# A change to a kernel

A Trainium2 kernel in raw Bass. Each change is traced through the code before it is run; then its result is given, and at the end why.

## The inputs

From the reference program:

~~~python
kernel_name = 'mk_cond_resid_d4_seqx_r4_29bfe0'
~~~

The reference program's inputs, by name, type and shape:

~~~text
x: float32 [64, 64, 256]
cond_1024: float32 [64, 256]
L0_cond_Wq: float32 [256, 256]
L0_cond_bq: float32 [256]
L0_cond_Wk_is: float32 [256, 256]
L0_cond_bk_is: float32 [256]
L0_cond_Wv_is: float32 [256, 256]
L0_cond_bv_is: float32 [256]
L0_cond_Wg: float32 [256, 1024]
L0_cond_bg: float32 [1024]
L0_cond_Wk_cs: float32 [256, 256]
L0_cond_bk_cs: float32 [256]
L0_cond_Wv_cs: float32 [256, 256]
L0_cond_bv_cs: float32 [256]
L0_cond_Wo_is: float32 [256, 256]
L0_cond_bo_is: float32 [256]
L0_cond_Wo_cs: float32 [256, 256]
L0_cond_bo_cs: float32 [256]
L0_cond_Wgate: float32 [512, 256]
L0_cond_bgate: float32 [256]
L0_cond_W1: float32 [256, 1024]
L0_cond_b1: float32 [1024]
L0_cond_W2: float32 [1024, 256]
L0_cond_b2: float32 [256]
L0_cond_ln1_g: float32 [256]
L0_cond_ln1_b: float32 [256]
L0_cond_ln2_g: float32 [256]
L0_cond_ln2_b: float32 [256]
L0_cond_Wout: float32 [256, 256]
L0_cond_bout: float32 [256]
L1_cond_Wx: float32 [256, 256]
L1_cond_Wh: float32 [256, 256]
L1_cond_b: float32 [256]
L2_cond_Wx: float32 [256, 1024]
L2_cond_Wh: float32 [256, 1024]
L2_cond_b: float32 [1024]
L3_cond_conv_b: float32 [256]
L3_cond_Wp: float32 [256, 128]
L3_cond_bp: float32 [128]
L3_cond_Ws: float32 [256, 64]
L3_cond_bs: float32 [64]
L3_cond_A_log: float32 [64]
L3_cond_dt_log: float32 [64]
L3_cond_Wo: float32 [64, 256]
L3_cond_bo: float32 [256]
~~~

## The kernel

This version passes the check below. Parts that the changes do not touch are left out, as marked.

~~~python
from contextlib import ExitStack
import concourse.bass as bass
from concourse import mybir
ALU = mybir.AluOpType
ACT = mybir.ActivationFunctionType
AX = mybir.AxisListType
F32 = mybir.dt.float32
BF16 = mybir.dt.bfloat16
P = 128
B, T, D = 64, 64, 256
H, DH, NK = 16, 16, 4
KT = D // P
HG = P // DH
CB = 8
CN = CB * T
NCH = B // CB
PAIRS = CB // 2
FF = 4 * D
FT = FF // P
# ... lines 20 to 23 left out
def cond_resid_kernel(nc, a, out):
    ctx = ExitStack()
    with ctx:
        def sem(name):
            return ctx.enter_context(nc.semaphore(name))
        arena = ctx.enter_context(nc.sbuf_tensor("arena", [P, 52800], F32))
        psum = ctx.enter_context(nc.psum_tensor("psum", [P, 8, 512], F32))
        taken = [0]
        def carve(*dims):
            n = 1
            for d in dims:
                n *= d
            v = arena[:, taken[0]:taken[0] + n]
            taken[0] += n
            assert taken[0] <= 52800, taken[0]
            names = "abcd"[:len(dims)]
            if len(dims) == 1:
                return v
            return v.rearrange(f"p ({' '.join(names)}) -> p {' '.join(names)}",
                               **{n: d for n, d in zip(names, dims)})
        ident = carve(P)
        xT_all = carve(KT, T, B)
        phase_start = taken[0]
        overlay = phase_start + (T + B) * D
        wq, wk, wv = carve(KT, D), carve(KT, D), carve(KT, D)
        w_is = carve(KT, 2 * D)
        w_cs = carve(KT, 2 * D)
        w1 = carve(KT, FF)
        w2 = carve(FT, D)
        wout = carve(KT, D)
        cols = carve(40)
# ... lines 55 to 73 stand in the diff
        lnb = carve(PAIRS, D)
        x1_res = carve(PAIRS, D)
        ffT = carve(KT, CN)
        hT = carve(FT, CN)
        xres = carve(KT, CN)
# ... lines 79 to 83 left out
        zT, qT, kT = carve(KT, CN), carve(KT, CN), carve(KT, CN)
        k_bd = carve(KT, HG, CN)
        x2T = hT[:, 4:4 + KT, :]
        wog_is = hT[:, 0:2, 0:D]
        wog_cs = hT[:, 0:2, D:2 * D]
        wgate = hT[:, 2:4, :].rearrange("p a b -> p (a b)").rearrange("p (k n) -> p k n", k=4)
        wg = hT[:, 4:8, :].rearrange("p a b -> p (a b)").rearrange("p (k n) -> p k n", k=KT)
# ... lines 91 to 102 stand in the diff
        NCOLS = 2 * (len(COLS0) - 1) + FT
        bgc = proj3[:, 0, 0:8]
# ... lines 105 to 107 left out
        s_ps = psum[:, 0:2, :]
        pT_ps = psum[:, 0:2, :].rearrange("p a (b n) -> p (a b) n", n=P)
# ... lines 110 to 117 stand in the diff
        ld_first = sem("ld_first")
        ld_cond = sem("ld_cond")
        ld_gate = sem("ld_gate")
# ... lines 121 to 129 stand in the diff
        gt_done = sem("gt_done")
        kcs_ps = sem("kcs_ps")
        kcs_done = sem("kcs_done")
        vcs_ps = sem("vcs_ps")
        vcs_done = sem("vcs_done")
        cst_ps = sem("cst_ps")
        cst_done = sem("cst_done")
        row_ps = sem("row_ps")
        row_done = sem("row_done")
# ... lines 139 to 145 left out
        pv_ps = sem("pv_ps")
        a_ps = sem("a_ps")
# ... lines 148 to 170 left out
        cspt_done = sem("cspt_done")
        ctx_done = sem("ctx_done")
# ... lines 173 to 181 left out
        gelu_done = sem("gelu_done")
        y_done = sem("y_done")
# ... lines 184 to 190 stand in the diff
        rstd1 = sem("rstd1")
        xh1 = sem("xh1")
# ... lines 193 to 201 left out
        def diag_rows(h):
            return slice(h * DH, (h + 1) * DH)
        kp = "(k p) n -> p k n"
        loads = []
        loads.append((wq, a["L0_cond_Wq"].rearrange(kp, p=P)))
        loads.append((wk, a["L0_cond_Wk_is"].rearrange(kp, p=P)))
        loads.append((wv, a["L0_cond_Wv_is"].rearrange(kp, p=P)))
        loads.append((zT, a["xT"].rearrange(kp, p=P)[:, :, 0:CN]))
        loads.append((cols[:, 0:NCOLS], a["cols0"]))
        first_loads, loads = loads, []
        loads.append((condT, a["condT"].rearrange(kp, p=P)))
        loads.append((wg, a["L0_cond_Wg"].rearrange(kp, p=P)))
        loads.append((bgc, a["bg_cols"]))
        loads.append((wvcs, a["L0_cond_Wv_cs"].rearrange(kp, p=P)))
        loads.append((wkcs, a["L0_cond_Wk_cs"].rearrange(kp, p=P)))
# ... lines 217 to 223 stand in the diff
        loads.append((wog_is, a["Wo_isT"].rearrange(kp, p=P)))
        loads.append((wog_cs, a["Wo_csT"].rearrange(kp, p=P)))
        loads.append((wgate, a["L0_cond_Wgate"].rearrange(kp, p=P)))
        gate_loads, loads = loads, []
        loads.append((w1, a["L0_cond_W1"].rearrange(kp, p=P)))
        loads.append((w2, a["L0_cond_W2"].rearrange(kp, p=P)))
        loads.append((wout, a["L0_cond_Wout"].rearrange(kp, p=P)))
        loads.append((ln1_g_row, a["L0_cond_ln1_g"].partition_broadcast(P)))
        loads.append((x1_b_row, a["L0_cond_ln1_b"].partition_broadcast(P)))
        loads.append((x1_res[:, 0, :], a["L0_cond_b2"].partition_broadcast(P)))
        loads.append((bias3[:, 2 * D:3 * D], a["L0_cond_bgate"].partition_broadcast(P)))
        LD_W = 16 * len(loads)
# ... lines 236 to 340 left out
        def sp_tail(sp):
            def load(landed, dst, src):
                sp.dma_start(dst, src).then_inc(landed, 16)
            sp.wait_ge(pv_ps, PAIRS * NCH)
# ... lines 345 to 358 left out
            sp.wait_ge(xout_done, KT * NCH)
# ... lines 360 to 362 left out
            def store(t):
                sp.wait_ge(x3n_done, t + 1)
                apart(sp)
                sp.dma_start(x3_dram[bass.ds(t - 1, 2)].rearrange("o b n -> (o b) n"), x3n).then_inc(st_x3, 16)
                for r in range(2):
                    sp.dma_start(x3r_dram[bass.ds(T - t - r, 1)].rearrange("o b n -> (o b) n"),
                                 x3n[B * r:B * (r + 1)]).then_inc(st_x3r, 16)
# ... lines 370 to 372 left out
            sp.wait_ge(st_x3r, 16 * LATE)
# ... lines 374 to 376 left out
            sp.wait_ge(st_x3, 8 * T)
            sp.wait_ge(st_x3r, 16 * T)
            load(ld_x3r, x3r[0:T - LATE], x3r_dram[0:T - LATE])
            sp.wait_ge(conv_ps, 16)
# ... lines 381 to 386 left out
            for g in range(8):
                sp.wait_ge(o_done, 2 * (g + 1))
                sp.dma_start(out_tiles[:, tiles(g), :], x3t[:, 4 * g:4 * g + 4, :]
                             ).then_inc(st_out, 16)
            sp.wait_ge(st_out, 16 * 8)
        def pe_tail(pe):
            mm = pe.matmul
# ... lines 394 to 525 left out
        def dve_tail(dve):
            tt = dve.tensor_tensor
            def cell(t):
# ... lines 529 to 531 left out
                tt(fc, ifo[:, 1, :], cc, ALU.mult).then_inc(fc_done, 1)
                dve.wait_ge(g_done, t + 1)
                tt(ig, ifo[:, 0, :], gg, ALU.mult).then_inc(ig_done, 1)
                dve.wait_ge(fc_done, t + 1)
                dve.wait_ge(ig_done, t + 1)
                tt(cc, fc, ig, ALU.add).then_inc(c_done, 1)
# ... lines 538 to 542 left out
            def layer1_out(t, r):
# ... lines 544 to 546 left out
                tt(x2s[r], h1T_ps, x1s[r], ALU.add).then_inc(x2_done, 1)
            def hidden(t, r):
                dve.wait_ge(tc_done, t + 1)
                dve.wait_ge(h2t_ps, t)
                tt(h2n, ifo[:, 2, :], tc, ALU.mult).then_inc(h2_done, 1)
# ... lines 552 to 558 left out
                tt(x3s[r], hT_ps, x2s[r], ALU.add).then_inc(x3_done, 1)
# ... lines 560 to 577 left out
            dve.scalar_tensor_tensor(out=cols3[:, 9:11], in0=cols3[:, 3:5], scalar=0.0, in1=cols3[:, 7:9],
                                     op0=ALU.max, op1=ALU.add).then_inc(col3, 1)
            dve.wait_ge(col3, 2)
            tt(cols3[:, 11:12], cols3[:, 9:10], cols3[:, 10:11], ALU.mult).then_inc(col3, 1)
# ... lines 582 to 590 left out
            dve.tensor_scalar(dd, dd, cols3[:, 12:13], None, ALU.mult).then_inc(col3, 1)
# ... lines 592 to 595 left out
            def softplus(j):
                r = j % 2
                dve.wait_ge(ln_done, j + 1)
                dve.scalar_tensor_tensor(out=bt[:, r, :], in0=bt[:, r, :], scalar=0.0, in1=soft[:, r, :], op0=ALU.max,
                                         op1=ALU.add).then_inc(sp_done, 1)
            def drive(j):
                dve.wait_ge(sp_done, j + 1)
                dve.scalar_tensor_tensor(out=u[:, j, :], in0=u[:, j, :], scalar=cols3[:, 10:11], in1=bt[:, j % 2, :],
                                         op0=ALU.mult, op1=ALU.mult).then_inc(v_done, 1)
# ... lines 605 to 610 left out
            def read_out(j):
# ... lines 612 to 614 left out
                tt(y3[:, j % 2, :], st3[:, j % 2, :], ct[:, j % 2, :], ALU.mult).then_inc(yy_done, 1)
            def out_add(m):
                dve.wait_ge(xb_done, m // 4 + 1)
                dve.wait_ge(yo_ps, m + 1)
                rows = x3t[:, 2 * m:2 * m + 2, :].rearrange("p a n -> p (a n)")
                tt(rows, psum[:, 2 + m % 4, :], rows, ALU.add).then_inc(o_done, 1)
            def copy_conv(j, g):
# ... lines 622 to 625 left out
                for k in range(KT):
                    dve.tensor_scalar(
                        cvT[g // 2][:, k, g % 2 * 256:(g % 2 + 1) * 256].rearrange("p (b t) -> p b t", t=T),
                        conv_t[:, :, k, :], cols3[:, 5 + k:6 + k], None, ALU.add).then_inc(cvt_done, 1)
# ... lines 630 to 660 left out
        def act_tail(act):
            ac = act.activation
            def gates(t, r):
# ... lines 664 to 666 left out
                ac(ifo, a2[:, 0:3], ACT.Sigmoid).then_inc(ifo_done, 1)
                ac(gg, a2[:, 3], ACT.Tanh).then_inc(g_done, 1)
            def layer1(t, r):
                act.wait_ge(a1_ps, t + 1)
                act.wait_ge(h1t_ps, t)
                ac(h1n, psum[:, r, 0:P], ACT.Tanh).then_inc(h1_done, 1)
            def cell_tanh(t):
                act.wait_ge(c_done, t + 1)
                ac(tc, cc, ACT.Tanh).then_inc(tc_done, 1)
            def rows(t):
# ... lines 677 to 679 left out
                ac(x3n, psum[:, 6, 0:D], ACT.Copy).then_inc(x3n_done, 2)
# ... lines 681 to 692 left out
            def log_part(dst, src, n0):
                ac(dst, src, ACT.Abs).then_inc(abs_done, 1)
                act.wait_ge(abs_done, n0 + 1)
                ac(dst, dst, ACT.Exp, scale=-1.0).then_inc(ex_done, 1)
# ... lines 697 to 704 left out
            for j in range(4):
# ... lines 706 to 711 left out
                ac(ct[:, r, :], psum[:, 7, :], ACT.Tanh, bias=cols3[:, 2:3]).then_inc(ct_done, 1)
        def pool_tail(pool):
# ... lines 714 to 735 left out
            for q in range(4):
                pool.wait_ge(ld_x3t, 16 * 17)
                pool.tensor_tensor(x3t[:, 8 * q:8 * q + 8, :], x3t[:, 8 * q:8 * q + 8, :],
                                   bo_row.unsqueeze(1).broadcast_to([P, 8, D]), ALU.add
# ... lines 740 to 750 left out
        def _(sp):
            def load(landed, dst, src):
                sp.dma_start(dst, src).then_inc(landed, 16)
            def load_zt(n):
# ... lines 755 to 767 stand in the diff
                sp.wait_ge(kt_done, KT * (c + 1))
                apart(sp)
                sp.wait_ge(scores_ps, PAIRS * c)
                for h in range(HG):
                    sp.dma_start(k_bd[diag_rows(h), :, h, :], kT[diag_rows(h)]).then_inc(ld_kbd, 16)
            for dst, dram in first_loads:
                load(ld_first, dst, dram)
            for dst, dram in cond_loads:
                load(ld_cond, dst, dram)
# ... lines 777 to 789 stand in the diff
                if q is not None:
                    sp.wait_ge(iz_done, PAIRS * q)
                    apart(sp)
                    load(ld_zn, z_nat, a["x_nat"].rearrange("(c i p) n -> c p i n", i=PAIRS, p=P)[q])
# ... lines 794 to 802 stand in the diff
        @block.tensor
        def _(pe):
            mm = pe.matmul
            def condition():
                for jk in range(NK * KT):
                    for k in range(KT):
                        x = mm(psum[:, 6, jk * B:(jk + 1) * B], wg[:, k, jk * P:(jk + 1) * P], condT[:, k, :],
                               start=k == 0, stop=k == 1)
                x.then_inc(gt_ps, 1)
# ... lines 812 to 820 stand in the diff
                    for k in range(KT):
                        x = mm(psum[:, 7, g * 256:(g + 1) * 256], wkcs[:, k, g * P:(g + 1) * P], gtT[:, :, k, :],
                               start=k == 0, stop=k == 1)
# ... lines 824 to 830 stand in the diff
                            x = mm(psum[:, 4 + i, m * D:(m + 1) * D], wt[:, k, m * P:(m + 1) * P], wgate[:, g0 + k, :],
                                   start=k == 0, stop=k == 1)
                x.then_inc(gm_ps, 1)
                for i, (w, b) in enumerate(((w_is, "bv_is"), (w_cs, "bv_cs"))):
                    for m in range(KT):
                        for k in range(KT):
# ... lines 837 to 845 stand in the diff
                        x = mm(psum[:, 7, i * D + k * P:i * D + (k + 1) * P], c_[:, k:k + 1].broadcast_to([P, P]),
                               ident, start=True, stop=True)
                for i, c_ in enumerate((c_is, c_cs)):
                    for k in range(KT):
                        x = mm(psum[:, 6, D:2 * D], c_[:, k:k + 1].broadcast_to([P, P]), wgate[:, 2 * i + k, :],
                               start=i + k == 0, stop=i + k == 2)
                x.then_inc(row_ps, 1)
                pe.wait_ge(pe_w, 2)
            def keys(n, q):
                pe.wait_ge(ld_zt, 16 * n)
                if q is not None:
                    pe.wait_ge(y_done, PAIRS * q + 2)
                else:
                    pe.wait_ge(v0_done, 4 * n)
                    pe.wait_ge(v1_done, 4 * n)
                for g in range(KT):
                    for k in range(KT):
                        x = mm(psum[:, 4 + g, :], wk[:, k, g * P:(g + 1) * P], zT[:, k, :], start=k == 0, stop=k == 1)
                    x.then_inc(kq_ps, 1)
            def queries(n, q):
                if q is not None:
                    pe.wait_ge(y_done, PAIRS * (q + 1))
                else:
                    pe.wait_ge(qt_done, KT * n)
                for g in range(KT):
                    for k in range(KT):
                        x = mm(psum[:, 6 + g, :], wq[:, k, g * P:(g + 1) * P], zT[:, k, :], start=k == 0, stop=k == 1)
                    x.then_inc(kq_ps, 1)
            def values(n):
                for i in range(2):
                    pe.wait_ge(kt_done, KT * n + i + 1)
                    for b in range(2):
                        for k in range(KT):
                            x = mm(psum[:, 4 + i, b * D:(b + 1) * D], zT[:, k, (2 * i + b) * P:(2 * i + b + 1) * P],
                                   wv[:, k, :], start=k == 0, stop=k == 1)
                    x.then_inc(v_ps, 1)
            def scores(c, p):
                if p == 0:
                    pe.wait_ge(qt_done, KT * (c + 1))
                    pe.wait_ge(ld_kbd, 16 * HG * (c + 1))
# ... lines 886 to 888 left out
                pe.wait_ge(cspt_done, 2 * (PAIRS * c + p))
                for g in range(KT):
# ... lines 891 to 893 left out
                    for half in range(2):
                        b = 2 * p + half
                        x = mm(s_ps[half * 64:half * 64 + 64, g, :], qT[:, g, b * T:(b + 1) * T],
                               k_bd[:, g, :, b * T:(b + 1) * T], start=False, stop=True)
                for g in range(KT):
                    for half in range(2):
                        b = 2 * p + half
                        x = mm(cs_ps[half * 64:half * 64 + 64, g * 32:(g + 1) * 32], qT[:, g, b * T:(b + 1) * T],
                               kcs_bd[:, g, :, b * NK:(b + 1) * NK], start=True, stop=True)
                x.then_inc(scores_ps, 1)
            def transposes(c, p):
# ... lines 905 to 908 left out
                pe.wait_ge(cspt_done, 2 * (PAIRS * c + p))
                apart(pe)
                pe.transpose(cspT_ps, cs_e.rearrange("p a b -> p (a b)"), ident).then_inc(pt_ps, 1)
            def pv(c, p):
# ... lines 913 to 935 stand in the diff
                    pe.wait_ge(x2t_done, KT * q)
# ... lines 937 to 939 left out
                bank = 4 + 2 * (i % 2)
# ... lines 941 to 952 stand in the diff
                    for i in range(PAIRS):
                        if k == 0:
                            pe.wait_ge(normalised, PAIRS * q + i + 1)
                        x = pe.transpose(psum[:, bank + k, i * P:(i + 1) * P], lnb[:, i, k * P:(k + 1) * P], ident)
                    x.then_inc(turned, 1)
            def ff_up(q, i):
# ... lines 959 to 965 left out
                for k in range(KT):
                    x = mm(psum[:, 4 + i % 4, :], w1[:, k, i * P:(i + 1) * P], ffT[:, k, :], start=k == 0, stop=k == 1)
                x.then_inc(ff_ps, 1)
            def ff_down(q, i):
                for k in range(FT):
# ... lines 971 to 976 left out
                    x = mm(psum[:, 4 + i, 0:D], hT[:, k, i * P:(i + 1) * P], w2[:, k, :], start=k == 0,
                           stop=k == FT - 1)
                x.then_inc(c_ps, 1)
            def out_proj(q, m):
                pe.wait_ge(x2t_done, KT * (q + 1))
                for k in range(KT):
                    x = mm(psum[:, 6 + m, :], wout[:, k, m * P:(m + 1) * P], x2T[:, k, :], start=k == 0, stop=k == 1)
                x.then_inc(wout_ps, 1)
            def step(c, q, n):
                nq = n if n is not None else NCH
                after = n + 1 if n is not None else NCH
                for p in range(PAIRS):
                    if c is not None:
# ... lines 990 to 1003 stand in the diff
                                project(q, i, nq)
# ... lines 1005 to 1022 left out
                    if q is not None:
                        if p == 0:
                            project(q, 3, nq)
                        if p == 1:
# ... lines 1027 to 1036 stand in the diff
                if q is not None:
                    pe.wait_ge(qt_done, KT * after)
                    pe.wait_ge(y_done, PAIRS * (q + 1))
                    turn(q, xh2, x2t_ps, 6)
            def first():
                pe.wait_ge(ld_first, LD_FIRST)
                keys(0, None)
                queries(0, None)
                values(0)
# ... lines 1046 to 1053 left out
        def values_of(i, half, h2):
            src = psum[64 * half:64 * half + 64, 4 + i, :].rearrange("p (b j h e) -> p b j h e", b=2, h=2, e=DH)
            return v_bd[64 * h2:64 * h2 + 64, 4 * i + half:4 * i + 4:2, :, h2, :], src[:, :, :, h2, :]
        def row_stats(dve, q, i, done, st):
            dve.wait_ge(done, PAIRS * q + i + 1)
            dve.bn_stats(bn6[:, i, :], lnb[:, i, :]).then_inc(st, 1)
        def layer_norm(dve, q, ks):
# ... lines 1061 to 1066 left out
            dve.tensor_scalar(ve, mv[:, :, 1], EPS, None, ALU.add).then_inc(ves, 1)
            dve.wait_ge(rs, q + 1)
            for i in range(PAIRS):
                dve.tensor_scalar(lnb[:, i, :], lnb[:, i, :], mv[:, i, 0:1], rstd[:, i:i + 1], ALU.subtract,
                                  ALU.mult).then_inc(xh, 1)
        @block.vector
        def _(dve):
            tt, ts = dve.tensor_tensor, dve.tensor_scalar
            def setup():
                dve.wait_ge(ld_cond, LD_COND)
                dve.tensor_copy(mask_l[:], ident[:, 0:T]).then_inc(mask_done, 1)
                dve.tensor_copy(mask_r[:], mask_f).then_inc(mask_done, 1)
# ... lines 1079 to 1088 stand in the diff
                       psum[:, 7, g * 256:(g + 1) * 256].rearrange("p (j b) -> p j b", b=B),
                       col("bk_cs", g), None, ALU.add).then_inc(kcs_done, 1)
            def gate_weights():
                dve.wait_ge(gm_ps, 1)
                for i, w in enumerate((w_is, w_cs)):
                    dve.tensor_copy(w[:, :, D:2 * D], psum[:, 4 + i, :].rearrange("p (m n) -> p m n", m=KT)
                                    ).then_inc(pe_w, 1)
                dve.wait_ge(cst_ps, 1)
                tt(c_is, psum[:, 6, 0:2], cols[:, COL["bo_is"]:COL["bo_is"] + 2], ALU.add).then_inc(cst_done, 1)
                tt(c_cs, psum[:, 6, 2:4], cols[:, COL["bo_cs"]:COL["bo_cs"] + 2], ALU.add).then_inc(cst_done, 1)
            def bias_rows():
                dve.wait_ge(ld_w, LD_W)
                tt(x1_b_row, x1_b_row, x1_res[:, 0, :], ALU.add).then_inc(half_done, 1)
                dve.wait_ge(row_ps, 1)
# ... lines 1103 to 1109 stand in the diff
                    dve.wait_ge(kq_ps, 4 * n + 3 + g)
                    ts(qT[:, g, :], psum[:, 6 + g, :], col("bq", g), None, ALU.add).then_inc(qt_done, 1)
                dve.wait_ge(pv_ps, PAIRS * n)
                dve.wait_ge(v_ps, 2 * n + 2)
                for half in range(2):
                    for h2 in range(2):
                        dst, src = values_of(1, half, h2)
                        dve.tensor_copy(dst, src).then_inc(v1_done, 1)
            s3 = s_ps.rearrange("p g (h k) -> p (g h) k", k=T)
            e3 = e.rearrange("p (h k) -> p h k", k=T)
            cs3 = cs_ps.rearrange("p (h j) -> p h j", j=NK)
            def maxima(c, p):
                dve.wait_ge(scores_ps, PAIRS * c + p + 1)
                dve.tensor_reduce(nmax, s3, AX.X, ALU.max).then_inc(nmax_done, 1)
                dve.tensor_reduce(csm, cs3, AX.X, ALU.max).then_inc(csmax_done, 1)
            def shift(c, p):
# ... lines 1126 to 1128 left out
                tt(e3, s3, nmax.unsqueeze(2).broadcast_to([P, H, T]), ALU.subtract).then_inc(sub_done, 1)
                dve.wait_ge(csmax_done, u)
                tt(cs_e, cs3, csm.unsqueeze(2).broadcast_to([P, H, NK]), ALU.subtract).then_inc(cssub_done, 1)
            def sums(c, p):
                u = PAIRS * c + p + 1
                dve.wait_ge(exp_done, u)
                dve.tensor_reduce(rsum, e3, AX.X, ALU.add).then_inc(rsum_done, 1)
                dve.wait_ge(csexp_done, u)
                dve.tensor_reduce(css, cs_e, AX.X, ALU.add).then_inc(cssum_done, 1)
# ... lines 1138 to 1140 left out
                tt(e3, e3, rinv.unsqueeze(2).broadcast_to([P, H, T]), ALU.mult).then_inc(p_done, 1)
# ... lines 1142 to 1144 left out
                tt(cs_e, cs_e, css.unsqueeze(2).broadcast_to([P, H, NK]), ALU.mult).then_inc(csp_done, 1)
            def copy_pT(c, p):
                dve.wait_ge(pt_ps, PAIRS * c + p + 1)
                dve.wait_ge(pv_ps, PAIRS * c + p)
                dve.tensor_copy(pT[:, 0:4, :], pT_ps[:, 0:4, :]).then_inc(pt0_done, 1)
            def add_bias(q, i):
                dve.wait_ge(a_ps, PAIRS * q + i + 1)
                dve.wait_ge(f_done, count(PAIRS * q + i - 1))
                banks = psum[:, 4 + 2 * (i % 2):6 + 2 * (i % 2), :].rearrange("p a n -> p (a n)")
                tt(proj3[:, i % 2], banks[:, 0:3 * D], bias3, ALU.add).then_inc(abias_done, 1)
            def fuse(q, i):
# ... lines 1156 to 1159 left out
                dve.scalar_tensor_tensor(out=x3[:, 1], in0=x3[:, 2], scalar=1.0, in1=x3[:, 1], op0=ALU.add,
                                         op1=ALU.mult).then_inc(gm_done, 1)
# ... lines 1162 to 1165 left out
                dve.scalar_tensor_tensor(out=lnb[:, i, :], in0=x3[:, 1], scalar=0.5, in1=x3[:, 0], op0=ALU.mult,
                                         op1=ALU.add).then_inc(f_done, 1)
# ... lines 1168 to 1172 left out
            def add_ff(q, i):
# ... lines 1174 to 1177 left out
                tt(lnb[:, i, :], psum[:, 4 + i, 0:D], x1_res[:, i, :], ALU.add).then_inc(y_done, 1)
            def residual(q):
                dve.wait_ge(ld_xr, 16 * (q + 1))
                for m in range(KT):
                    dve.wait_ge(wout_ps, KT * q + m + 1)
                    dve.scalar_tensor_tensor(
# ... lines 1184 to 1186 left out
                        op1=ALU.add).then_inc(xout_done, 1)
            def split_biases():
                dve.wait_ge(ld_bias, 32)
                dve.wait_ge(bones, 3)
                for i in range(3):
# ... lines 1192 to 1194 left out
                    if i < 2:
                        dve.tensor_copy(bpart, brow).then_inc(bpart_done, 1)
                        dve.wait_ge(bpart_done, 2 * i + 2)
                        tt(brow, brow, bpart, ALU.subtract).then_inc(brest_done, 1)
            def step(c, q, n):
                for p in range(PAIRS):
# ... lines 1201 to 1213 left out
                    if c is not None:
                        sums(c, p)
# ... lines 1216 to 1222 stand in the diff
                            fuse(q, 0)
                            add_bias(q, 2)
                        if p == 2:
                            add_ff(q, 0)
                        if p == 3:
                            row_stats(dve, q, 0, y_done, st2)
                            row_stats(dve, q, 1, y_done, st2)
                            add_ff(q, 2)
                            row_stats(dve, q, 2, y_done, st2)
# ... lines 1232 to 1237 stand in the diff
                            fuse(q, 1)
                            add_bias(q, 3)
# ... lines 1240 to 1267 left out
        def _(act):
            ac = act.activation
            def keys(n):
                act.wait_ge(ld_kbd, 16 * HG * n)
                for g in range(KT):
                    act.wait_ge(kq_ps, 4 * n + g + 1)
                    ac(kT[:, g, :], psum[:, 4 + g, :], ACT.Identity, bias=col("bk_is", g)).then_inc(kt_done, 1)
            def values(n):
                act.wait_ge(pv_ps, PAIRS * n)
                act.wait_ge(v_ps, 2 * n + 1)
                for half in range(2):
                    for h2 in range(2):
                        dst, src = values_of(0, half, h2)
                        ac(dst, src, ACT.Copy).then_inc(v0_done, 1)
            def exps(c, p):
                u = PAIRS * c + p + 1
                act.wait_ge(sub_done, u)
                ac(e, e, ACT.Exp, scale=SCALE).then_inc(exp_done, 1)
                act.wait_ge(cssub_done, u)
                ac(cs_e, cs_e, ACT.Exp, scale=SCALE).then_inc(csexp_done, 1)
            def copies(c, p):
                u = PAIRS * c + p + 1
                act.wait_ge(pt_ps, u)
                act.wait_ge(pv_ps, count(u - 1))
                ac(pT[:, 4:8, :], pT_ps[:, 4:8, :], ACT.Copy).then_inc(pt1_done, 1)
                if p == 0 and isinstance(c, int) and c == 0:
# ... lines 1294 to 1305 stand in the diff
                ac(g, g, ACT.Tanh, scale=0.5).then_inc(th_done, 1)
            def gelu(q, i):
# ... lines 1308 to 1313 left out
                ac(hT[:, i, :], psum[:, 4 + i % 4, :], ACT.Gelu, bias=cols[:, c0:c0 + 1]
                   ).then_inc(gelu_done, 1)
            def step(c, q, n):
# ... lines 1317 to 1324 stand in the diff
                            gate(q, 1)
                        if p == 1:
                            for i in range(4):
                                gelu(q, i)
                        if p == 2:
                            for i in range(5, 8):
# ... lines 1331 to 1336 stand in the diff
                            gate(q, 3)
                        if p == 1:
                            gelu(q, 4)
                    if n is not None and q is not None and p == 3:
# ... lines 1341 to 1346 stand in the diff
                act.wait_ge(half_done, 2)
                act.wait_ge(ld_first, LD_FIRST)
                keys(0)
                values(0)
# ... lines 1351 to 1353 left out
        def _(pool):
            tt = pool.tensor_tensor
            def spread_cond(c):
                pool.wait_ge(scores_ps, PAIRS * c)
                for g in range(KT):
# ... lines 1359 to 1368 stand in the diff
                pool.memset(ones, 1.0).then_inc(bones, 1)
# ... lines 1370 to 1379 left out
            def mix(q, i):
# ... lines 1381 to 1383 left out
                tt(x3[:, 1], x3[:, 1], x3[:, 0], ALU.subtract).then_inc(dd_done, 1)
# ... lines 1385 to 1387 left out
                tt(x3[:, 0], x3[:, 0], z_nat[:, i, :], ALU.add).then_inc(iz_done, 1)
            def tail(q, p):
                if p == 0:
# ... lines 1391 to 1393 left out
                    tt(rstd, ve, neg_half, ALU.pow).then_inc(rstd1, 1)
# ... lines 1395 to 1404 left out
                if p == 3:
                    pool.wait_ge(ve2, q + 1)
                    tt(rstd, ve, neg_half, ALU.pow).then_inc(rstd2, 1)
            def first():
                pool.memset(k_bd, 0.0).then_inc(zero_done, 1)
                pool.memset(cs_pT, 0.0).then_inc(zero_done, 1)
# ... lines 1411 to 1454 left out
~~~

## The check

Each version is built for the chip and then run in the instruction-level simulator with its race detector on. The run must end, and the outputs must be finite and agree with the reference within bounds. A version can fail by a data race, a semaphore race, a deadlock, NaN or inf, wrong values, a read of memory that it has not written, or a refusal by the build. The simulator fills memory that was never written with NaN and refuses most reads of bytes that still belong to an earlier tile. The race detector takes semaphore waits and drains, with what follows from them, as order. Queue order serves between TensorE's matmuls and transposes, except in the row-tile case below; on another engine it does not order a compute instruction's write after an earlier compute instruction's read, whatever the distance. It also counts as data races, when nothing orders them, two engines on one PSUM bank and 32-partition quadrant, reads included; two matmuls from different row tiles of one tiling mode into one bank and quadrant; and two Pool instructions in which different Q7 cores both read or both write the same 16 partitions, the cores being counted from each operand's start partition. A wait on an engine's compute instruction covers its earlier compute instructions. Most reads of SBUF or PSUM bytes last written under another tensor's name are refused, padding included.

## Change 1, to the kernel above

~~~diff
--- before.py
+++ after.py
@@ -55,19 +55,17 @@
         bias3 = carve(3 * D)
         ln1_g_row, x1_b_row = carve(D), carve(D)
         hmask = carve(HG)
-        vmask = carve(D)
+        par = carve(2)
         neg_half = carve(PAIRS)
         kcsT = carve(KT, B, NK)
         kcs_bd = carve(KT, HG, CB * NK)
-        vcs_rep = carve(PAIRS, D)
-        vcs_bd = carve(PAIRS, D)
+        vw = carve(PAIRS, 2 * D)
         v_bd = carve(CB, H // 2, 2, DH)
         e = carve(2 * 512)
         pT = carve(2 * PAIRS, P)
-        contexts = carve(2 * KT, CN)
-        ctxT, csxT = contexts[:, 0:KT], contexts[:, KT:2 * KT]
+        ctxT = carve(KT, CN)
         cs_e = carve(H, NK)
-        cs_pT = carve(P)
+        cs_pT = carve(PAIRS, P)
         stats = carve(5 * H)
         proj3 = carve(2, 3 * D)
         z_nat = carve(PAIRS, D)
@@ -91,12 +89,13 @@
         wkcs, wvcs = (xres[:, k, :].rearrange("p (k n) -> p k n", k=KT) for k in range(2))
         condT = z_nat[:, 0, 0:KT * B].rearrange("p (k n) -> p k n", k=KT)
         gtT = z_nat[:, 1:3, :].rearrange("p a b -> p (a b)").rearrange("p (j k b) -> p j k b", j=NK, k=KT)
-        vcs_nat = lnb[0:B]
+        vcsT = lnb.rearrange("p a b -> p (a b)").rearrange("p (h g m n) -> p h g m n", h=2, g=KT, m=2)
+        vw_stage = hT.rearrange("p (s r) n -> p s r n", s=2)
         mask_f = x1_res[:, 1, 0:T]
         c_is, c_cs = cols[:, 32:34], cols[:, 34:36]
         mask_l = ctx.enter_context(nc.sbuf_tensor("mask_l", [P, T], BF16))
         mask_r = ctx.enter_context(nc.sbuf_tensor("mask_r", [P, T], BF16))
-        vcs_dram = nc.dram_tensor("vcs_dram", (NK, B, D), F32, kind="Internal").ap()
+        vw_dram = nc.dram_tensor("vw_dram", (H * NK, B, 2 * D), F32, kind="Internal").ap()
         x3_dram = nc.dram_tensor("x3_dram", (T, B, D), F32, kind="Internal").ap()
         x3r_dram = nc.dram_tensor("x3r_dram", (T, B, D), F32, kind="Internal").ap()
         COL = {name: 2 * i for i, name in enumerate(COLS0)}
@@ -110,8 +109,6 @@
         ctx_ps = psum[:, 2, 0:256].rearrange("p (g n) -> p g n", g=KT)
         cs_ps = psum[:, 3, 0:64]
         cspT_ps = psum[0:64, 3, 64:192]
-        contexts_ps = psum[:, 2, :].rearrange("p (g n) -> p g n", n=P)
-        csx_ps = psum[:, 2, 256:512].rearrange("p (g n) -> p g n", g=KT)
         nmax, rsum, rinv, csm, css = (stats[:, i * H:(i + 1) * H] for i in range(5))
         passed = sem("passed")
         ld_w = sem("ld_w")
@@ -121,9 +118,12 @@
         ld_zt = sem("ld_zt")
         ld_zn = sem("ld_zn")
         ld_xr = sem("ld_xr")
-        ld_vcs = sem("ld_vcs")
+        ld_vw = sem("ld_vw")
         ld_kbd = sem("ld_kbd")
-        st_vcs = sem("st_vcs")
+        st_vw = [sem(f"st_vw_{m}") for m in range(2)]
+        vw_ps = sem("vw_ps")
+        vw_done = [sem(f"vw_done_{e}") for e in range(2)]
+        par_done = sem("par_done")
         pe_w = sem("pe_w")
         gm_ps = sem("gm_ps")
         gt_ps = sem("gt_ps")
@@ -184,7 +184,6 @@
         x2t_done = sem("x2t_done")
         xout_done = sem("xout_done")
         kcsbd_done = sem("kcsbd_done")
-        vcsbd_done = sem("vcsbd_done")
         st1 = sem("st1")
         mv1 = sem("mv1")
         ve1 = sem("ve1")
@@ -217,7 +216,6 @@
         loads.append((mask_f, a["mask"]))
         loads.append((hmask, a["hmask"]))
         loads.append((ident, a["ident"]))
-        loads.append((vmask, a["vmask"]))
         cond_loads, loads = loads, []
         loads.append((w_is[:, :, 0:D], a["L0_cond_Wo_is"].rearrange(kp, p=P)))
         loads.append((w_cs[:, :, 0:D], a["L0_cond_Wo_cs"].rearrange(kp, p=P)))
@@ -755,13 +753,18 @@
                 sp.wait_ge(v_ps, 2 * n)
                 apart(sp)
                 load(ld_zt, zT, a["xT"].rearrange(kp, p=P)[:, :, bass.ds(n * CN, CN)])
-            def load_vcs(c):
+            def store_vw(u):
+                m, g, odd = u // 4, u // 2 % 2, u % 2
+                for e in range(2):
+                    sp.wait_ge(vw_done[e], 2 * (u + 1))
+                dst = vw_dram.rearrange("(g r o j) (m b) n -> m g o j b r n", g=KT, r=4, o=2, m=2)[m, g, odd]
+                for j in range(NK):
+                    sp.dma_start(dst[j], vw_stage[32 * j:32 * j + 32, 1 - u % 2]).then_inc(st_vw[m], 16)
+            def load_vw(c):
                 apart(sp)
-                src = vcs_dram.rearrange("j (i s) n -> s j i n", s=2)[:, :, bass.ds(c * PAIRS, PAIRS), :]
+                src = vw_dram.rearrange("q (i s) n -> s q i n", s=2)[:, :, bass.ds(c * PAIRS, PAIRS), :]
                 for half in range(2):
-                    for j in range(NK):
-                        sp.dma_start(vcs_rep[64 * half + j:64 * half + 64:NK],
-                                     src[half, j].unsqueeze(0).broadcast_to([H, PAIRS, D])).then_inc(ld_vcs, 16)
+                    sp.dma_start(vw[64 * half:64 * half + 64], src[half]).then_inc(ld_vw, 16)
             def spread_k(c):
                 sp.wait_ge(zero_done, 1)
                 apart(sp)
@@ -777,13 +780,15 @@
             spread_k(0)
             for dst, dram in gate_loads:
                 load(ld_gate, dst, dram)
-            sp.wait_ge(vcs_done, NK)
-            sp.dma_start(vcs_dram.rearrange("j b n -> b j n"), vcs_nat).then_inc(st_vcs, 16)
-            sp.wait_ge(st_vcs, 16)
-            load_vcs(0)
             load_zt(1)
             for dst, dram in loads:
                 load(ld_w, dst, dram)
+            for u in range(8):
+                store_vw(u)
+                if u == 5:
+                    sp.wait_ge(st_vw[0], 16 * 16)
+                    load_vw(0)
+            sp.wait_ge(st_vw[1], 16 * 16)
             def step(c, q, n):
                 if n is not None and since(n, 2):
                     load_zt(n)
@@ -794,9 +799,10 @@
                     sp.wait_ge(xout_done, KT * q)
                     apart(sp)
                     load(ld_xr, xres, a["xT"].rearrange(kp, p=P)[:, :, bass.ds(q * CN, CN)])
+                if q is not None and c is not None:
+                    sp.wait_ge(a_ps, PAIRS * (q + 1))
+                    load_vw(c)
                 if n is not None:
-                    sp.wait_ge(vcsbd_done, n)
-                    load_vcs(n)
                     spread_k(n)
             pipeline(sp, lambda: None, step)
             sp_tail(sp)
@@ -812,9 +818,9 @@
                 pe.wait_ge(gt_done, 1)
                 pe.wait_ge(v0_done, 4)
                 pe.wait_ge(v1_done, 4)
-                for j in range(NK):
+                for g in range(KT):
                     for k in range(KT):
-                        x = mm(psum[0:B, 4 + j // 2, (j % 2) * D:(j % 2 + 1) * D], gtT[:, j, k, :], wvcs[:, k, :],
+                        x = mm(psum[:, 4, g * 256:(g + 1) * 256], wvcs[:, k, g * P:(g + 1) * P], gtT[:, :, k, :],
                                start=k == 0, stop=k == 1)
                 x.then_inc(vcs_ps, 1)
                 for g in range(KT):
@@ -824,7 +830,7 @@
                 x.then_inc(kcs_ps, 1)
             def gate_weights():
                 pe.wait_ge(ld_gate, LD_GATE)
-                pe.wait_ge(vcs_done, NK)
+                pe.wait_ge(vcs_done, 4)
                 for i, (wt, g0) in enumerate(((wog_is, 0), (wog_cs, 2))):
                     for m in range(KT):
                         for k in range(KT):
@@ -837,9 +843,22 @@
                             x = mm(psum[:, 6, 2 * i + m:2 * i + m + 1], w[:, k, m * P:(m + 1) * P], col(b, k),
                                    start=k == 0, stop=k == 1)
                 x.then_inc(cst_ps, 1)
+            def fold_values(u):
+                m, g, odd = u // 4, u // 2 % 2, u % 2
+                if u == 0:
+                    pe.wait_ge(pe_w, 2)
+                    pe.wait_ge(cst_done, 2)
+                for e in range(2):
+                    pe.wait_ge(vw_done[e], 2 * u)
+                for r in range(4):
+                    rows = slice(32 * r, 32 * r + 32)
+                    x = mm(psum[:, 4 + r, :], vcsT[rows, odd, g, m, :], w_cs[rows, g, :], start=True, stop=True)
+                x.then_inc(vw_ps, 1)
             def bias_rows():
                 pe.wait_ge(ld_w, LD_W)
                 pe.wait_ge(cst_done, 2)
+                for e in range(2):
+                    pe.wait_ge(vw_done[e], 2)
                 pe.wait_ge(kcs_done, 2)
                 for i, c_ in enumerate((c_is, c_cs)):
                     for k in range(KT):
@@ -913,23 +932,21 @@
                 if p == 0:
                     pe.wait_ge(v0_done, 4 * (c + 1))
                     pe.wait_ge(v1_done, 4 * (c + 1))
-                    pe.wait_ge(vcsbd_done, c + 1)
                 pe.wait_ge(pt0_done, PAIRS * c + p + 1)
                 pe.wait_ge(pt1_done, PAIRS * c + p + 1)
                 pe.wait_ge(ctx_done, PAIRS * c + p)
                 for g in range(KT):
                     for half in range(2):
                         for j in range(4):
-                            mm(ctx_ps[32 * j:32 * j + 32, g, half * 64:half * 64 + 64],
+                            x = mm(ctx_ps[32 * j:32 * j + 32, g, half * 64:half * 64 + 64],
                                v_bd[:, 2 * p + half, 4 * g + j].rearrange("p h e -> p (h e)"),
                                pT[:, 4 * g + j, half * 64:half * 64 + 64], start=True, stop=True)
-                pe.wait_ge(cspt_done, 2 * (PAIRS * c + p + 1))
-                for g in range(KT):
-                    x = mm(csx_ps[:, g, :], vcs_bd[:, p, g * P:(g + 1) * P], cs_pT[:], start=True, stop=True)
                 x.then_inc(pv_ps, 1)
             def project(q, i, nq):
                 if i == 0:
                     pe.wait_ge(ctx_done, PAIRS * (q + 1))
+                    pe.wait_ge(cspt_done, 2 * PAIRS * (q + 1))
+                    pe.wait_ge(ld_vw, 32 * (q + 1))
                     pe.wait_ge(v0_done, 4 * nq)
                     pe.wait_ge(v1_done, 4 * nq)
                 if i == 1:
@@ -941,12 +958,10 @@
                 t = slice(i * P, (i + 1) * P)
                 for k in range(KT):
                     mm(psum[:, bank, 0:D], ctxT[:, k, t], w_is[:, k, 0:D], start=k == 0, stop=k == 1)
-                for k in range(KT):
-                    mm(psum[:, bank, D:2 * D], csxT[:, k, t], w_cs[:, k, 0:D], start=k == 0, stop=k == 1)
+                mm(psum[:, bank, D:2 * D], cs_pT[:, i, :], vw[:, i, 0:D], start=True, stop=True)
                 for k in range(KT):
                     mm(psum[:, bank + 1, 0:D], ctxT[:, k, t], w_is[:, k, D:2 * D], start=k == 0, stop=False)
-                for k in range(KT):
-                    x = mm(psum[:, bank + 1, 0:D], csxT[:, k, t], w_cs[:, k, D:2 * D], start=False, stop=k == 1)
+                x = mm(psum[:, bank + 1, 0:D], cs_pT[:, i, :], vw[:, i, D:2 * D], start=False, stop=True)
                 x.then_inc(a_ps, 1)
             def turn(q, normalised, turned, bank):
                 for k in range(KT):
@@ -990,14 +1005,10 @@
                         scores(c, p)
                     if q is None and p == 0:
                         gate_weights()
+                    if q is None and p > 0:
+                        fold_values(2 * p - 2)
                     if q is None and p == 1:
                         bias_rows()
-                        keys(n, None)
-                    if q is None and p == 2:
-                        pe.wait_ge(row_done, 2)
-                        queries(n, None)
-                    if q is None and p == 3:
-                        values(n)
                     if q is not None:
                         if p == 0:
                             for i in range(3):
@@ -1027,10 +1038,22 @@
                             ff_up(q, 4)
                         if p == 2:
                             ff_down(q, 1)
+                    if q is None and p > 0:
+                        if p == 1:
+                            pe.wait_ge(row_done, 2)
+                        fold_values(2 * p - 1)
                     if n is not None and q is not None and p == 3:
                         keys(n, q)
                     if c is not None:
                         pv(c, p)
+                if q is None:
+                    fold_values(6)
+                    fold_values(7)
+                    for e in range(2):
+                        pe.wait_ge(vw_done[e], 16)
+                    keys(n, None)
+                    queries(n, None)
+                    values(n)
                 if n is not None and q is not None:
                     queries(n, q)
                     values(n)
@@ -1079,10 +1102,15 @@
                 dve.wait_ge(gt_ps, 1)
                 tt(gtT.rearrange("p j k b -> p (j k) b"), psum[:, 6, :].rearrange("p (a b) -> p a b", b=B),
                    bgc.unsqueeze(2).broadcast_to([P, NK * KT, B]), ALU.add).then_inc(gt_done, 1)
+                for odd in range(2):
+                    dve.tensor_reduce(par[:, odd:odd + 1], hmask[:, odd:HG:2], AX.X, ALU.add).then_inc(par_done, 1)
+                dve.wait_ge(par_done, 2)
                 dve.wait_ge(vcs_ps, 1)
-                for j in range(NK):
-                    dve.tensor_copy(vcs_nat[:, j, :], psum[0:B, 4 + j // 2, (j % 2) * D:(j % 2 + 1) * D]
-                                    ).then_inc(vcs_done, 1)
+                for odd in range(2):
+                    for g in range(KT):
+                        ts(vcsT[:, odd, g].rearrange("p m (j b) -> p m j b", j=NK),
+                           psum[:, 4, g * 256:(g + 1) * 256].rearrange("p (j m b) -> p m j b", j=NK, m=2),
+                           par[:, odd:odd + 1], None, ALU.mult).then_inc(vcs_done, 1)
                 dve.wait_ge(kcs_ps, 1)
                 for g in range(KT):
                     ts(kcsT[:, g].rearrange("p b j -> p j b"),
@@ -1103,7 +1131,12 @@
                 dve.tensor_copy(bias3[:, 0:2 * D], psum[:, 7, :]).then_inc(row_done, 1)
                 tt(bias3[:, 2 * D:3 * D], psum[:, 6, D:2 * D], bias3[:, 2 * D:3 * D], ALU.add
                    ).then_inc(row_done, 1)
-                dve.wait_ge(st_vcs, 16)
+            def fold_copy(u):
+                dve.wait_ge(vw_ps, u + 1)
+                if u > 1:
+                    dve.wait_ge(st_vw[(u - 2) // 4], 64 * ((u - 2) % 4 + 1))
+                for r in range(2):
+                    dve.tensor_copy(vw_stage[:, 1 - u % 2, r, :], psum[:, 4 + r, :]).then_inc(vw_done[0], 1)
             def qkv(n):
                 dve.wait_ge(scores_ps, PAIRS * n)
                 for g in range(KT):
@@ -1216,7 +1249,10 @@
                     if q is None and p == 0:
                         gate_weights()
                     if q is None and p == 1:
+                        fold_copy(0)
                         bias_rows()
+                    if q is None and p > 1:
+                        fold_copy(2 * p - 2)
                     if q is not None:
                         if p == 0:
                             add_bias(q, 1)
@@ -1232,6 +1268,11 @@
                             add_ff(q, 3)
                     if c is not None:
                         copy_pT(c, p)
+                    if q is None and p > 0:
+                        fold_copy(2 * p - 1)
+                    if q is None and p == 3:
+                        fold_copy(6)
+                        fold_copy(7)
                     if q is not None:
                         if p == 0:
                             row_stats(dve, q, 0, f_done, st1)
@@ -1294,12 +1335,18 @@
                     act.wait_ge(zero_done, 2)
                 for half in range(2):
                     d = slice(half * 64, half * 64 + 64)
-                    ac(cs_pT[d, d], cspT_ps[:, d], ACT.Copy).then_inc(cspt_done, 1)
+                    ac(cs_pT[d, p, d], cspT_ps[:, d], ACT.Copy).then_inc(cspt_done, 1)
             def copy_contexts(c, p):
                 act.wait_ge(pv_ps, PAIRS * c + p + 1)
                 if p == 0:
                     act.wait_ge(a_ps, PAIRS * c)
-                ac(contexts[:, :, p * P:(p + 1) * P], contexts_ps, ACT.Copy).then_inc(ctx_done, 1)
+                ac(ctxT[:, :, p * P:(p + 1) * P], ctx_ps, ACT.Copy).then_inc(ctx_done, 1)
+            def fold_copy(u):
+                act.wait_ge(vw_ps, u + 1)
+                if u > 1:
+                    act.wait_ge(st_vw[(u - 2) // 4], 64 * ((u - 2) % 4 + 1))
+                for r in range(2, 4):
+                    ac(vw_stage[:, 1 - u % 2, r, :], psum[:, 4 + r, :], ACT.Copy).then_inc(vw_done[1], 1)
             def gate(q, i):
                 act.wait_ge(abias_done, PAIRS * q + i + 1)
                 g = proj3[:, i % 2, 2 * D:3 * D]
@@ -1317,8 +1364,8 @@
                 for p in range(PAIRS):
                     if c is not None:
                         exps(c, p)
-                    if q is None and p == 1:
-                        keys(n)
+                    if q is None and p > 0:
+                        fold_copy(2 * p - 2)
                     if q is not None:
                         if p == 0:
                             gate(q, 0)
@@ -1331,6 +1378,8 @@
                                 gelu(q, i)
                     if c is not None:
                         copies(c, p)
+                    if q is None and p > 0:
+                        fold_copy(2 * p - 1)
                     if q is not None:
                         if p == 0:
                             gate(q, 2)
@@ -1341,6 +1390,10 @@
                         keys(n)
                     if c is not None:
                         copy_contexts(c, p)
+                if q is None:
+                    fold_copy(6)
+                    fold_copy(7)
+                    keys(n)
                 if n is not None:
                     values(n)
             def first():
@@ -1359,10 +1412,6 @@
                     tt(kcs_bd[:, g], kcsT[:, g, bass.ds(c * CB, CB), :].rearrange("p b j -> p (b j)").unsqueeze(1)
                        .broadcast_to([P, HG, CB * NK]), hmask.unsqueeze(2).broadcast_to([P, HG, CB * NK]),
                        ALU.mult).then_inc(kcsbd_done, 1)
-                pool.wait_ge(pv_ps, PAIRS * c)
-                pool.wait_ge(ld_vcs, 16 * 2 * NK * (c + 1))
-                tt(vcs_bd, vcs_rep, vmask.unsqueeze(1).broadcast_to([P, PAIRS, D]),
-                   ALU.mult).then_inc(vcsbd_done, 1)
             def clear_biases():
                 pool.wait_ge(ld_bias, 32)
                 pool.memset(bparts, 0.0).then_inc(bones, 1)
~~~

### Trace

1. The hunks, in order.
 - Carves: `vmask`, `vcs_rep`, `vcs_bd` and `contexts` go. `par`, `vw = carve(PAIRS, 2 * D)`, `ctxT` and a four-slot `cs_pT` arrive.
 - Aliases: `vcsT` lies over `lnb`, `vw_stage` over `hT`; DRAM `vw_dram` replaces `vcs_dram`.
 - PSUM names and semaphores: `contexts_ps` and `csx_ps` go; `ld_vw`, `st_vw[0..1]`, `vw_ps`, `vw_done[0..1]` and `par_done` arrive.
 - Loads: `vmask` is dropped.
 - SP: `store_vw`, `load_vw`, an eight-trip prologue, and a load gated by `a_ps`.
 - PE: `vcs` is produced transposed in bank 4; `fold_values` uses banks 4 to 7; `pv` loses its conditioning half; `project` uses `cs_pT` and `vw`; the first step is reordered.
 - DVE: `par`, masked `vcsT`, `fold_copy`.
 - ACT: `cs_pT` slots, `ctxT`, `fold_copy`.
 - Pool: the `vcs_bd` product goes.

2. Sizes. Added words: `par` 2, `vw` 4*512 = 2048, `cs_pT` 512, `ctxT` 1024. Removed: `vmask` 256, `vcs_rep` and `vcs_bd` 1024 each, `contexts` 2048, the old `cs_pT` 128. The sum is 3586 against 4480, so the carves take fewer words. `lnb` has 1024 words = 2*2*2*128, so `vcsT` has n = 128. `hT` is 8 by 512, so `vw_stage` is [P, 2, 4, 512]. Both fit.

3. `fold_values(u)`: K = 32 rows at partitions 32r, M = 128, N = 512, output `psum[:, 4 + r, :]`. Could row tiles collide in a bank? Each r has its own bank, and 512 fp32 fill exactly one. Bank reuse waits on `vw_done[e]` >= 2u for both engines. For u = 0, `pe_w` 2 and `cst_done` 2 cover the earlier readers of banks 4, 5 and 6. The DVE read of bank 7 for `kcsT` precedes the `pe_w` copies on DVE, and a wait on an engine's compute instruction covers its earlier compute instructions. This closes.

4. Staging memory. u = 0 writes `vw_stage[:, 1]` = `hT[:, 4:8]`, where `wg` lay; `condition` has finished with it. u = 1 writes `hT[:, 0:4]`, holding `wog_*` and `wgate`. Does `bias_rows` still read `wgate`? PE runs `bias_rows`, then waits `row_done` 2 before `fold_values(1)`, and both copiers wait `vw_ps` >= 2. Closed by the copiers' wait for `vw_ps` >= 2, since a wait on an engine's compute instruction covers its earlier compute instructions. `bias_rows` itself writes banks 7 and 6 after `vw_done[e]` >= 2, so fold 0's copies are out.

5. `vcsT` layout. The output is `rearrange("p m (j b) -> p m j b", j=NK)`, shape [128, 2, 4, 32]. The input is `rearrange("p (j m b) -> p j m b", j=NK, m=2)`, shape [128, 4, 2, 32]. The middle dimensions are in opposite orders. Both views are contiguous over 256 words, so an element-order pairing is a straight copy: word 32 of `vcsT[:, odd, g]` gets source j = 0, batch 32. What does the store expect there? `dst[j]` takes stage partitions 32j to 32j+31 as conditioning row j, batches 32m + b, so word 32 must be j = 1, batch 0. The contents are therefore permuted wrongly. The neighbouring `kcsT` line reorders its output to "p j b", matching its input. Either the builder rejects unequal shapes or the values are wrong; the Trainium skill does not say which. On the code alone this operation cannot give right results.

6. Store traffic. Each `store_vw(u)` issues four DMAs, `.then_inc(st_vw[m], 16)`, so 64 per unit and 256 per m. SP's `sp.wait_ge(st_vw[0], 16 * 16)` comes at u = 5; stores 4 and 5 count on `st_vw[1]`, so 256 can come only from stores 0 to 3. The last wait, 256 on `st_vw[1]`, is also a full total. Both close.

7. The slot-reuse wait is `dve.wait_ge(st_vw[(u - 2) // 4], 64 * ((u - 2) % 4 + 1))`, and ACT has the same. For u = 2 it is `st_vw[0]` >= 64, meant as store 0 landed. Can store 1 already be counting? `store_vw(1)` waits only `vw_done[e]` >= 4, met once both engines finish `fold_copy(1)`, which each does before `fold_copy(2)`. SP does not wait for store 0 to land before issuing store 1. So eight DMAs can be in flight on one semaphore while two engines wait for 64.

8. Does SP order restore it? The Trainium skill's DMA page says completion is not FIFO per issuing engine, and that two in-flight DMAs sharing one semaphore can satisfy the earlier count with the later one's increments. For instance three DMAs of store 0 (48) plus 16 of store 1 make 64 while store 0's fourth still reads slot 1. `fold_copy(2)` then overwrites that slot. PE's `fold_values(2)` waits only on `vw_done`, so it adds no order with the store.

9. A middle trip, u = 4: wait `st_vw[0]` >= 192 for store 2, while store 3 may bring the total to 256; the same fault. For u = 5 the target is 256, the full total, which closes. For u = 6 the target is 64 on `st_vw[1]` for store 4, with store 5 free to count as well; the same fault. For u = 7 it is 128, with store 6 able to count once its copies are done.

10. Deadlock. PE order is fold 0 and 1 at p = 1, 2 and 3 at p = 2, 4 and 5 at p = 3, then 6 and 7. DVE and ACT copy in the same order. The `ld_w` loads precede the stores on SP, so `bias_rows` can proceed. No cycle shows in the printed lines.

11. The steady state. `load_vw(c)` waits `a_ps` >= 4(q+1), so readers of the old `vw` are done; PE waits `ld_vw` >= 32(q+1), two DMAs of 16 per load, one group at a time. The initial batches 0 to 7 lie in m = 0, complete after stores 0 to 3. `cs_pT` is zeroed before the `zero_done` 2 wait, and `project` waits `cspt_done` 8(q+1). These close.

12. Weighing. Step 5 is wrong on every schedule, but whether the builder objects to the shapes is unsettled, and wrong numbers would be found only at the end. Steps 7 to 9 are a wait that increments of different stores can meet, which the check names directly and which arises in the prologue, before outputs are compared. The forecast is a semaphore race on `st_vw`, with a build refusal on step 5 as the main alternative and wrong values behind both.

Verdict before the run: it fails with a semaphore race (chance of passing: 4 in 100).

### Result

The version failed with a semaphore race.

~~~text
SemaphoreRace: Activation (I-4304) waits for semaphore $110 st_vw_0 >= 64, which can be met by SP (I-95) (incremented it to 16), SP (I-96) (incremented it to 32), SP (I-97) (incremented it to 48), SP (I-98) (incremented it to 64) and also by SP (I-101) (incremented it to 80), SP (I-102) (incremented it to 96), SP (I-103) (incremented it to 112), SP (I-104) (incremented it to 128): on hardware the wait may pass after either.
~~~

## Trying a fix

Steps 7 to 9 found this. Activation I-4304 is the wait for `st_vw_0 >= 64` in `fold_copy(2)`; I-95 to I-98 are store 0 and I-101 to I-104 store 1. A repair must give each staging slot its own count, with every target recounted. Step 5's crossed `vcsT` view is mended too.

~~~diff
--- before.py
+++ after.py
@@ -760,5 +760,5 @@
                 dst = vw_dram.rearrange("(g r o j) (m b) n -> m g o j b r n", g=KT, r=4, o=2, m=2)[m, g, odd]
                 for j in range(NK):
-                    sp.dma_start(dst[j], vw_stage[32 * j:32 * j + 32, 1 - u % 2]).then_inc(st_vw[m], 16)
+                    sp.dma_start(dst[j], vw_stage[32 * j:32 * j + 32, 1 - u % 2]).then_inc(st_vw[u % 2], 16)
             def load_vw(c):
                 apart(sp)
@@ -787,6 +787,8 @@
                 store_vw(u)
                 if u == 5:
-                    sp.wait_ge(st_vw[0], 16 * 16)
+                    sp.wait_ge(st_vw[0], 16 * 12)
+                    sp.wait_ge(st_vw[1], 16 * 12)
                     load_vw(0)
+            sp.wait_ge(st_vw[0], 16 * 16)
             sp.wait_ge(st_vw[1], 16 * 16)
             def step(c, q, n):
@@ -1109,5 +1111,5 @@
                 for odd in range(2):
                     for g in range(KT):
-                        ts(vcsT[:, odd, g].rearrange("p m (j b) -> p m j b", j=NK),
+                        ts(vcsT[:, odd, g].rearrange("p m (j b) -> p j m b", j=NK),
                            psum[:, 4, g * 256:(g + 1) * 256].rearrange("p (j m b) -> p m j b", j=NK, m=2),
                            par[:, odd:odd + 1], None, ALU.mult).then_inc(vcs_done, 1)
@@ -1135,5 +1137,5 @@
                 dve.wait_ge(vw_ps, u + 1)
                 if u > 1:
-                    dve.wait_ge(st_vw[(u - 2) // 4], 64 * ((u - 2) % 4 + 1))
+                    dve.wait_ge(st_vw[u % 2], 64 * (u // 2))
                 for r in range(2):
                     dve.tensor_copy(vw_stage[:, 1 - u % 2, r, :], psum[:, 4 + r, :]).then_inc(vw_done[0], 1)
@@ -1345,5 +1347,5 @@
                 act.wait_ge(vw_ps, u + 1)
                 if u > 1:
-                    act.wait_ge(st_vw[(u - 2) // 4], 64 * ((u - 2) % 4 + 1))
+                    act.wait_ge(st_vw[u % 2], 64 * (u // 2))
                 for r in range(2, 4):
                     ac(vw_stage[:, 1 - u % 2, r, :], psum[:, 4 + r, :], ACT.Copy).then_inc(vw_done[1], 1)
~~~

Store u counts on its slot's semaphore, and store u + 2 is issued only after both engines passed `fold_copy(u + 2)`, which waited for store u. SP's waits are full totals: 192 on each after store 5, 256 on each at the end. The `vcsT` output now runs j, m, b like its source. The remaining risk is a hidden fault in left-out lines or in the values; the printed orders of `cs_pT`, `vw` and `hT` close, so a pass is likelier than not. Chance of passing: 77 in 100.

The patched version gave wrong values.

~~~text
output 0 (64, 64, 256): relative error 8.049e-01 (under 2e-2 is asked for); farthest at (27, 54, 43): 30.002622604370117 for -23.749906539916992
~~~

### A second try, on top of the first

The first try cured the semaphore race, since the run now reaches its end, but its sixth edit brought in the wrong values of output 0, relative error 8.049e-01. That edit followed step 5, which misreads the source view. The source line is `rearrange("p (j m b) -> p m j b", j=NK, m=2)`, shape [128, 2, 4, 32], and the change's own output view `"p m (j b) -> p m j b"` has the same order. Word 32 of `vcsT[:, odd, g]` was thus j = 1, batch 0, as `store_vw` expects. With the output turned to j, m, b, the source's m, j, b elements are paired in order: word 32 then takes source element 64, which is j = 2, batch 0, so conditioning rows and batches are mixed. The repair has to give both views one order again; restoring the output view alone does it.

~~~diff
--- before.py
+++ after.py
@@ -1111,5 +1111,5 @@
                 for odd in range(2):
                     for g in range(KT):
-                        ts(vcsT[:, odd, g].rearrange("p m (j b) -> p j m b", j=NK),
+                        ts(vcsT[:, odd, g].rearrange("p m (j b) -> p m j b", j=NK),
                            psum[:, 4, g * 256:(g + 1) * 256].rearrange("p (j m b) -> p m j b", j=NK, m=2),
                            par[:, odd:odd + 1], None, ALU.mult).then_inc(vcs_done, 1)
~~~

Both views run m, j, b again, so stage partition 32j + b holds row j and batch 32m + b, which the store and `load_vw` expect. The count per staging slot stays: 64 per store, 192 on each after store 5, 256 on each at the end, and it has already run without a race. The rest of the printed mapping was recounted and agrees. What remains is a values fault in left-out lines, which is unlikely. Chance of passing: 95 in 100.

The patched version passed the check.

The run confirms both parts together: one count per staging slot, and the `vcsT` line as the change had it; nothing was run on a chip. The patch cures the race. At `u == 5` SP also waits for stores 4 and 5 before `load_vw(0)`, more than that load needs. A count per slot is not the only repair, as "A repair must give each staging slot its own count" has it: SP could also wait for each store to land before it issues the next. The first try's "Step 5's crossed `vcsT` view is mended too" is false: its edit of the `vcsT` line, the third hunk as printed and not a sixth edit, broke a sound line, and the last patch only restores it.

## Why change 1 failed

The deciding rule is on the Trainium skill's DMA page: two DMAs in flight that share a semaphore can fill an earlier wait's count, and completion is not FIFO per issuing engine. A chip would be at risk too (not run): `fold_copy(2)` could overwrite bytes that store 0 still reads. Before the change the staging halves did not exist: one store of `vcs_nat` counted alone on `st_vcs`, to its full 16.

With `st_vw[u % 2]`, store 2 is the next on `st_vw[0]`. It needs `vw_done[e]` >= 6, so both engines have already passed their wait for store 0. An increment ordered after the wait cannot meet it early.

The wrong values had a rule of their own. An elementwise instruction pairs its views position by position, so turning one view alone permutes the data. The two patched versions, one failing and one passing, differ in nothing but the order of that output view.

The trace in hindsight. Steps 7 and 8 decided it.

Step 5 is false where it says "this operation cannot give right results" and "The contents are therefore permuted wrongly": the patched version has that `vcsT` line as the change wrote it, was built, and agreed with the reference, while the first try, which turned the output view, gave wrong values. The root is its reading of the input as [128, 4, 2, 32] with the middle dimensions "in opposite orders": the printed source view is m, j, b, shape [128, 2, 4, 32], like the output, and it is not contiguous. So "word 32 of `vcsT[:, odd, g]` gets source j = 0, batch 32" is false, and so is the choice between a refusal and wrong values. Step 12 is false with it: "Step 5 is wrong on every schedule". The change's shapes are equal, and even the unequal shapes of the first try were built.

Step 9 holds but omits u = 3: its wait for 128 can also be met with store 2's increments. The recounted totals of steps 2 and 6 hold.

To carry over. When several DMAs share one semaphore, check for each partial-count wait whether a DMA that it does not count can be issued both before that wait has passed and before the DMAs that it counts have landed. One semaphore per slot closes it where the next store on that slot is gated on the waiting engines' copies. Recheck a suspected second fault against its own lines before mending it along with the first.
